# A change to a kernel

A Trainium2 kernel in raw Bass. Each change is traced through the code before it is run; then its result is given, and at the end why.

## The inputs

From the reference program:

~~~python
kernel_name = 'mk_adaln_d1_jaxref_r4_555c22'
~~~

The reference program's inputs, by name, type and shape:

~~~text
L0_attn_x: float32 [4, 512, 512]
L0_attn_Wq: float32 [512, 2048]
L0_attn_bq: float32 [2048]
L0_attn_Wk: float32 [512, 2048]
L0_attn_bk: float32 [2048]
L0_attn_Wv: float32 [512, 2048]
L0_attn_bv: float32 [2048]
L0_attn_Wo: float32 [2048, 512]
L0_attn_bo: float32 [512]
L0_ffn_gate_weight: float32 [8, 512]
L0_ffn_w_gate: float32 [8, 352, 512]
L0_ffn_w_up: float32 [8, 352, 512]
L0_ffn_w_down: float32 [8, 512, 352]
L0_ffn_sw_gate: float32 [704, 512]
L0_ffn_sw_up: float32 [704, 512]
L0_ffn_sw_down: float32 [512, 704]
L0_c: float32 [4, 512]
L0_wmod: float32 [512, 3072]
~~~

## The kernel

This version passes the check below. Parts that the changes do not touch are left out, as marked.

~~~python
from contextlib import ExitStack
import numpy as np
import concourse.bass as bass
from concourse import mybir
F32 = mybir.dt.float32
F32R = mybir.dt.float32r
I32 = mybir.dt.int32
U32 = mybir.dt.uint32
ALU = mybir.AluOpType
ACT = mybir.ActivationFunctionType
AX_X = mybir.AxisListType.X
P = 128
D = 512
DC = D // P
# ... lines 15 to 24 left out
E = 8
F = 352
FC = 3
FK = [P, P, F - 2 * P]
NX = E + 2
WG, WU, WD = 0, DC * F, 2 * DC * F
WE = 2 * DC * F + FC * D
NCH = 4 * NIT
CH = NX * WE // NCH
NSLOT = 2 * NT + E - 1
NB1 = 6
NB2 = NT - NB1
R0 = NT + NB1
Z0 = R0 + NSLOT
NJ = Z0 + NB2
# ... lines 40 to 43 left out
W0 = WE + DC * E
W1 = 2 * W0
C_SEED = 7
def h2_stored(b):
    return 16 * (2 + 2 * b)
# ... lines 49 to 54 stand in the diff
def out_banks(m):
    return [4, 5, 6, 7] if isinstance(m, int) and m == NIT - 1 else [1, 0, 1, 0]
ROUTES = [slice(0, NT - TT), slice(NT - TT, NT)]
ROW_AT = [r * (r + 1) // 2 * P for r in range(TT)]
# ... lines 59 to 71 left out
K_NO = {v: k for k, v in enumerate([v for v, (i, _) in enumerate(HALVES) if UNITS[i][0] == "k"])}
NK = len(K_NO)
Q_NO = {what: k for k, what in enumerate(
# ... lines 75 to 83 left out
assert MOD_DONE in K_NO and MOD_DONE > max(MOD_AFTER) + 2
# ... lines 85 to 95 left out
def chunks_of(p, b, first):
    if first:
        return 0, 2
    if isinstance(p, int) and p == HP - 1 and b:
        return 0, 0
    return (-2, 2, 7, 12)[b], (4, 5, 5, 4)[b]
def stage1_order(plain, half):
    plain(0)
    plain(1)
    half(0)
    plain(2)
    plain(3)
    for v in range(1, NV):
        half(v)
COEFS = [("iota", NT * E), ("keep", E * NT), ("edges", E * NT), ("one_e", E), ("tiles", NSLOT * E),
         ("lane", P), ("slot_tile", NOH), ("token", NT)]
COEF_AT = {name: sum(w for _, w in COEFS[:i]) for i, (name, _) in enumerate(COEFS)}
COEF_W = sum(w for _, w in COEFS)
def coefficients():
    e, t, j = np.arange(E), np.arange(NT), np.arange(NSLOT)
# ... lines 116 to 125 left out
    flat = np.concatenate([np.asarray(rows[name], np.float32) for name, _ in COEFS])
# ... lines 127 to 129 left out
def adaln_layer(nc, x, wq, bq, wk, bk, wv, bv, wo, bo, gate_t, wexp, c_t, wmod, ident_in, causal_in,
                tri_in, coef_in, out):
    ctx = ExitStack()
    with ctx:
# ... lines 134 to 143 left out
        wx_hi_d = dram("experts_hi", (P, NX * WE))
        wx_lo_d = dram("experts_lo", (P, NX * WE))
        rows_d = dram("ffn_rows", (N, D))
        y_d = dram("slot_results", (NSLOT * P, D))
        bank = [ctx.enter_context(nc.psum_tensor(f"bank{i}", [P, T], F32)) for i in range(8)]
# ... lines 149 to 181 left out
        mod_early = sbuf(s1m, "mod_early", [P, 2, DC, D])
# ... lines 183 to 263 left out
        xt_hi = sbuf(s3, "xt_hi", [P, 2, DC, P], F32R)
        xt_lo = sbuf(s3, "xt_lo", [P, 2, DC, P], F32R)
# ... lines 266 to 276 left out
        w_hi = sbuf(s3, "w", [P, W1 + W0 + WE], F32R)
        w_lo = w_hi[:, W0:]
        ht_hi = sbuf(s3, "ht_hi", [P, FC, P], F32R)
        ht_lo = sbuf(s3, "ht_lo", [P, FC, P], F32R)
# ... lines 281 to 296 left out
        ids = sbuf(s3, "slot_tokens", [P, NSLOT], U32)
        j_le = sbuf(s3, "j_le", [P, NSLOT, E])
        j_f = sbuf(s3, "j_f", [P, 6, NSLOT + 1])
        j_u = sbuf(s3, "j_u", [P, 3, NSLOT], U32)
        tab = sbuf(s3, "tab", [P, 6, NSLOT], I32)
        s3.close()
        g_hi, g_lo = (w[:, 0:WUA].rearrange("p (c n) -> p c n", c=DC)[:, :, F:WGA] for w in (w_hi, w_lo))
# ... lines 304 to 308 left out
        modw_ld = {0: sem("modw_ld0"), 3: sem("modw_ld_later"), 2: sem("modw_ld2")}
        modw_ld[4] = modw_ld[5] = modw_ld[3]
# ... lines 311 to 410 left out
        ht_ok = sem("ht_ok")
        y_full = sem("y_full")
        y_gb = sem("y_gb")
        y_add = sem("y_add")
        y_ev = sem("y_ev")
# ... lines 416 to 427 left out
        ids_ok = sem("slot_tokens_ok")
        g_ld = [sem(f"g_ld{i}") for i in range(TT)]
        f_w1 = sem("f_w1")
        tile_eq_ok = sem("tile_eq_ok")
        f_ok = sem("f_ok")
        out_st = sem("out_st")
        block = ctx.enter_context(nc.Block())
        def wait_apart(eng, *waits):
            waits = [(s, v if isinstance(v, int) else eng.to_reg(v)) for s, v in waits]
            eng.wait_ge(c_ld, 16)
            for s, v in waits:
                eng.wait_ge(s, v)
        def turned_bank(b, i):
            return (2 + i, 4 + i, 4 + i % 2, (4, 5, 6, 3)[i])[b]
# ... lines 442 to 458 left out
        wmod_v = wmod.rearrange("(c p) n -> p c n", p=P)
# ... lines 460 to 475 left out
        def _(sp):
            sp.dma_start(c_in[:, :, :], c_t.rearrange("(c p) b -> p c b", p=P)).then_inc(c_ld, 16)
            def mod_weights(m, to):
                sp.dma_start(to, wmod_v[:, :, m * D:(m + 1) * D]).then_inc(modw_ld[m], 16)
# ... lines 480 to 483 left out
            mod_weights(0, stage[0])
            for t in range(TT):
                sp.dma_start(x_in[:, t, :], x_t[:, t, :]).then_inc(x0_ld[t], 16)
            for k in range(2):
                sp.dma_start(stage[1][:, 2 * k:2 * k + 2, :], wmod_v[:, 2 * k:2 * k + 2, D:2 * D]).then_inc(mod1_ld[k], 16)
            sp.dma_start(ident[:, :], ident_in).then_inc(const_ld, 16)
            sp.dma_start(causal[:, :], causal_in).then_inc(const_ld, 16)
            sp.dma_start(bq_c[:, :], bq).then_inc(const_ld, 16)
# ... lines 492 to 499 stand in the diff
            sp.dma_start(xs[2], x_t[:, 2 * TT:3 * TT, :]).then_inc(x_ld[1], 16)
            sp.dma_start(xs[3], x_t[:, 3 * TT:4 * TT, :]).then_inc(x_ld[2], 16)
            raw_weights(1)
            sp.wait_ge(mod_full, 4)
            mod_weights(5, w_x)
# ... lines 505 to 509 left out
            def store_h(k):
                sp.wait_ge(hlo_ok, 2 * TT * (k + 1))
                for which, part in enumerate((h_hi, h_lo)):
                    sp.dma_start(h_d[k, which], part[:, (2 * k + 1) * DC:(2 * k + 1) * DC + 2, :].bitcast(F32))                      .then_inc(h_st, 16)
            def load_h(k):
                for which, part in enumerate((h_hi, h_lo)):
# ... lines 516 to 524 left out
            def half(v):
                i, s = HALVES[v]
                kind, pair = UNITS[i]
                if v in RAW:
                    sp.wait_ge(ul_ok, 2 * (RAW[v] - 2) + 1)
                    sp.wait_ge(sum_ok, 4 * (RAW[v] - 1))
                    raw_weights(RAW[v])
                if v == 4:
                    sp.wait_ge(mod_ev, MOD_EV[5])
                    mod_weights(4, w_x)
                b0, b1 = 2 * s, 2 * s + 1
                if kind == "q":
                    for ready, b, h, slot in (((half_ok, sum_count(v, C22)), b1, 1, 3),
                                              ((half_ok, sum_count(v, C11)), b0, 0, 0),
                                              ((half_ok, sum_count(v, C12)), b1, 0, 1),
                                              ((half_ok, sum_count(v, C21)), b0, 1, 2)):
                        sp.wait_ge(*ready)
                        store_q(b, pair * 2 + h, slot)
                else:
                    kv = K_NO[v]
                    for k, (done, count, b, h) in enumerate(((k22_ok, kv + 1, b1, 1), (kl_ok, 3 * kv + 1, b0, 0),
                                                             (kl_ok, 3 * kv + 2, b1, 0), (kl_ok, 3 * kv + 3, b0, 1))):
                        e = ring_slot(4 * kv + k)
                        sp.wait_ge(done, count)
                        sp.dma_start(k_d[pair * B + b, :, :, h, :], ring[e].bitcast(F32)).then_inc(k_st[e], 16)
                        if v == NV - 1 and k == 0:
                            first_loads()
                if v in MOD_AFTER:
                    store_mod(MOD_AFTER[v])
                if v == 3:
                    sp.dma_start(bo_b[:, :], bo.to_broadcast([P, D])).then_inc(bo_ld, 16)
                if v == NV - 3:
                    sp.wait_ge(w_full, 7 * (NV - 2))
                    sp.dma_start(wv_raw[:, :, :], wv_v[:, :, 0:2 * P]).then_inc(wv_ld, 16)
                    for e in range(3):
                        sp.wait_ge(k_st[e], 16 * ring_uses(e, 16))
                    sp.dma_start(k_even[:, :, :, :].bitcast(F32).rearrange("p k h t -> p (k h t)"), k_v[:, 0, :])\
                      .then_inc(k_ld[0], 16)
                    for s in range(4):
                        sp.wait_ge(q_st[s], 16 * len(Q_NO))
                    load_q(0, 0)
                if v == NV - 2:
                    load_h(0)
                    sp.wait_ge(wv_ok, 1)
                    sp.wait_ge(q_ld, 16)
                    sp.dma_start(q_early[:, :, :], q_v[:, 1, :, 0:64]).then_inc(q_ld, 16)
# ... lines 571 to 582 left out
            stage1_order(plain, half)
# ... lines 584 to 595 left out
            def store_h2(b, lo=0, hi=TT):
                sp.wait_ge(h2_ok, b * TT + hi)
                sp.dma_start(rows_t[:, b * TT + lo:b * TT + hi, :], h2[:, lo:hi, :]).then_inc(h2_st, 16)
# ... lines 599 to 602 left out
            def load_shared(k, at, end):
                src = slice(E * WE + at, E * WE + end)
                for w, wx_d in ((w_hi, wx_hi_d), (w_lo, wx_lo_d)):
                    if k == 0:
                        sp.dma_start(w[:, 0:WUA].bitcast(F32).rearrange("p (c n) -> p c n", c=DC)[:, :, 0:F],
                                     wx_d[:, src].rearrange("p (c n) -> p c n", c=DC)).then_inc(we_ld[k], 16)
                    else:
                        to = slice(at + DC * E, end + DC * E)
                        sp.dma_start(w[:, to].bitcast(F32), wx_d[:, src]).then_inc(we_ld[k], 16)
            def step(p, b, first, last):
                n = p * B + b
                tail = b - 1 if isinstance(p, int) and p == HP - 1 else -1
# ... lines 615 to 637 left out
                if b == 1 and not (isinstance(p, int) and p == HP - 1):
                    nxt = (p + 1) * 2 * P
                    sp.wait_ge(wv_ok, p + 1)
                    sp.dma_start(wv_raw[:, :, :], wv_v[:, :, bass.ds(nxt, 2 * P)]).then_inc(wv_ld, 16)
# ... lines 642 to 659 left out
                if last:
# ... lines 661 to 665 left out
                    sp.wait_ge(v_full, NIT * 2)
                    for k in range(2):
                        sp.wait_ge(ch_st[k], 16 * NCH)
                    load_shared(0, WG, WU)
# ... lines 670 to 678 stand in the diff
            load_xr(3)
            def load_w(e, s):
                sp.dma_start(w_hi[:, s * W1:s * W1 + WE].bitcast(F32), wx_hi_d[:, e * WE:(e + 1) * WE]).then_inc(w_ld[s], 16)
                sp.dma_start(w_lo[:, s * W1:s * W1 + WE].bitcast(F32), wx_lo_d[:, e * WE:(e + 1) * WE]).then_inc(w_ld[s], 16)
# ... lines 683 to 710 left out
            sp.wait_ge(y_full, NT)
            load_w(0, 0)
            for m in range(NT + 4, R0):
                load_xin(m)
            sp.wait_ge(tab_ok, 1)
            def routed(r, k):
                n = r + R0
                nxt = sp.value_load(tab[0:1, 3, bass.ds(r, 1)], min_val=1, max_val=E + 1)
                load = [sp.value_load(tab[0:1, 4 + s, bass.ds(r, 1)], min_val=0, max_val=1) for s in range(2)]
                if not (isinstance(r, int) and r == 0):
                    store_y(r - 1, (k + 1) % 2)
                wait_apart(sp, (y_full, n))
                for s in range(2):
                    with sp.If(load[s]):
                        sp.dma_start(w_hi[:, s * W1:s * W1 + WE].bitcast(F32), wx_hi_d[:, bass.ds(nxt * WE, WE)])\
                          .then_inc(w_ld[s], 16)
                        sp.dma_start(w_lo[:, s * W1:s * W1 + WE].bitcast(F32), wx_lo_d[:, bass.ds(nxt * WE, WE)])\
                          .then_inc(w_ld[s], 16)
            def store_y(r, s):
                sp.wait_ge(y_ev, r + 1)
# ... lines 731 to 733 left out
            with sp.Fori(1, NSLOT // 2) as j:
                for k in range(2):
                    routed(j * 2 + k, k)
            routed(NSLOT - 1, 0)
            store_y(NSLOT - 1, 0)
            for i, t in enumerate(GATHER):
# ... lines 740 to 743 left out
        def _(pool):
# ... lines 745 to 749 left out
            def sums(i):
# ... lines 751 to 755 left out
                pool.tensor_tensor(s_raw[:, 2], w11, w21, ALU.subtract).then_inc(sum_ok, 1)
                pool.wait_ge(sum_ok, k + 1)
                pool.tensor_tensor(s_raw[:, 1], s_raw[:, 0], w11, ALU.subtract).then_inc(sum_ok, 1)
                pool.wait_ge(sum_ok, k + 3)
                pool.tensor_tensor(s_raw[:, 3], w12, s_raw[:, 1], ALU.subtract).then_inc(sum_ok, 1)
# ... lines 761 to 773 left out
            def run(what, base):
                for k, (raw, hi, lo, waits, done) in enumerate(what):
                    wait_apart(pool, *waits)
                    pool.tensor_copy(hi, raw).then_inc(split_hi, 1)
                    pool.wait_ge(split_hi, base + (k + 1))
                    pool.tensor_tensor(lo, raw, hi.bitcast(F32), ALU.subtract).then_inc(done, 1)
            def half(v):
                if v in SUMS:
                    sums(SUMS[v])
                if v in K_NO:
                    if v == NV - 1:
                        pool.wait_ge(w_full, 7 * NV)
                        run([(q_in[:, 0], q_nat_hi[:, 0], q_nat_lo[:, 0], [(q_ld, 16)], q_ok),
                             (q_in[:, 1], q_nat_hi[:, 1], q_nat_lo[:, 1], [], q_ok)], 0)
                    for k, src in ((1, e1_s), (2, ct[0]), (3, ct[1])):
                        n = 4 * K_NO[v] + k
                        e = ring_slot(n)
                        pool.wait_ge(kh_ok, n + 1)
                        pool.tensor_tensor(ring[e][:, 1, :], src, ring[e][:, 0, :].bitcast(F32),
                                           ALU.subtract).then_inc(kl_ok, 1)
            def base_of(p, b, first):
                if isinstance(p, int) and p == HP - 1 and b:
# ... lines 796 to 799 left out
            stage1_order(lambda b: None, half)
# ... lines 801 to 813 left out
            def c_rows(b, t):
                row, n = h2[:, t, :], b * TT + t + 1
                pool.wait_ge(c_xa, n)
                pool.tensor_tensor(row, row, mods[:, b, 2, :], ALU.mult).then_inc(c_scaled, 1)
                pool.wait_ge(c_scaled, n)
                pool.tensor_tensor(row, row, mods[:, b, 1, :], ALU.add).then_inc(h2_ok, 1)
# ... lines 820 to 836 left out
            def step(p, b, first, last):
# ... lines 838 to 840 left out
                at_end = isinstance(p, int) and p == HP - 1
                tail = b - 1 if at_end else -1
                k = [base]
                def split(raw, hi, lo, waits, done):
                    run([(raw, hi, lo, waits, done)], k[0])
# ... lines 846 to 889 left out
                if tail == 1:
                    loaded(1)
                    c_pre(1, [0])
                    c_rows(0, 0)
                    c_rows(0, 1)
                    c_pre(1, range(1, TT))
                if tail == 2:
                    c_rows(0, 2)
                    c_rows(0, 3)
# ... lines 899 to 905 left out
            def add_y(t, n, s):
                wait_apart(pool, (y_gb, n + 1))
# ... lines 908 to 911 left out
            c_rows(1, 0)
            c_rows(1, 1)
# ... lines 914 to 953 left out
            def gather_x(r):
                n = r + R0
# ... lines 956 to 961 left out
            for n in range(NT + 3, R0 - 2):
# ... lines 963 to 965 left out
            def weights_ready(r):
                loads = [pool.value_load(tab[0:1, 1 + s, bass.ds(r, 1)], min_val=32, max_val=32 * E)
                         for s in range(2)]
                own = [] if isinstance(r, int) and r == 0 else [(w_ready, r)]
# ... lines 970 to 974 left out
            add_shared(R0 - 2)
            add_shared(R0 - 1)
            for r in range(2, NSLOT):
                if r + 1 < NSLOT:
                    gather_x(r + 1)
                weights_ready(r)
            for s in range(2):
                pool.wait_ge(y_st[s], 16 * ((NSLOT + 1 - s) // 2))
            for i, t in enumerate(GATHER):
                if i >= TT:
                    pool.wait_ge(*finished(i - TT))
                if i == 2:
                    pool.wait_ge(y_full, Z0 + 1)
                for c, rows in enumerate((xr, h2)):
                    pool.indirect_dma_start(
                        out=rows[:, i % TT, :], out_offset=None, in_=y_d,
                        in_offset=bass.IndirectOffsetOnAxis(ap=pos_i[:, c, t:t + 1], axis=0),
                        bounds_check=NSLOT * P - 1, oob_is_err=True).then_inc(g_ld[i % TT], 16)
        @block.scalar
        def _(act):
            act.wait_ge(c_ld, 16)
            act.activation(c_silu[:, :, :], c_in[:, :, :], ACT.Silu).then_inc(silu_c, 1)
            for m in range(2):
                act.wait_ge(mod_full, m + 1)
                act.activation(mod_row[m], bank[(6, 0)[m]][0:B, :], ACT.Copy).then_inc(mod_ev, 1)
# ... lines 1000 to 1009 left out
            def high(b, i):
                act.wait_ge(*hidden_ok(b, i))
                act.activation(h_hi[:, b * DC:(b + 1) * DC, i * P:(i + 1) * P], hr[:, b % 2, :, i * P:(i + 1) * P],
                               ACT.Copy).then_inc(hhi_ok, 1)
            def t_high(k, parts):
                for j in parts:
# ... lines 1016 to 1019 left out
                    act.activation(t_part(j, k, 0), t_raw(j), ACT.Copy).then_inc(t_hi_ok, 1)
            def unit_high(i):
# ... lines 1022 to 1027 left out
                act.activation(nat[0][s], raw[i % 2], ACT.Copy).then_inc(uh_ok, 1)
                act.wait_ge(sum_ok, 4 * i + 4)
                act.activation(s_w[0][s], s_raw, ACT.Copy).then_inc(uh_ok, 1)
# ... lines 1031 to 1045 left out
            act.activation(mod_raw, bank[7][32:32 + B, :], ACT.Copy)
            act.activation(mod_row[3], bank[6][0:B, :], ACT.Copy).then_inc(mod_ev, 1)
# ... lines 1048 to 1066 left out
            def bias_rows(b):
                act.activation(acc[:, b * TT:(b + 1) * TT, :], bo_b[:, :].unsqueeze(1).to_broadcast([P, TT, D]),
                               ACT.Copy).then_inc(acc_ok, 1)
            def half(v):
                i, s = HALVES[v]
                kind, pair = UNITS[i]
                if v:
                    act.wait_ge(half_ok, sum_count(v - 1, C11))
                    if v - 1 in K_NO:
                        act.wait_ge(kl_ok, 3 * K_NO[v - 1] + 1)
                else:
                    act.wait_ge(wq0_ok, 1)
                act.wait_ge(w_full, 7 * v + 1)
                act.activation(e1_s, bank[half_banks(v)[0]][:, :], ACT.Copy).then_inc(e1_ok, 1)
                if v in PREPARE:
                    unit_high(PREPARE[v])
                if v == 0:
                    batch(2)
                    act.wait_ge(mod_full, MOD_ORDER.index(5) + 1)
                    act.activation(mod_raw5, bank[7][0:B, :], ACT.Copy).then_inc(mod_ev, 1)
                if v == NV - 3:
                    act.wait_ge(bo_ld, 16)
                    act.wait_ge(ul_ok, 2 * NU)
                    bias_rows(0)
                if v == NV - 2:
                    act.activation(ln_rs0[:, 0, 0:1], ident[:, 0:1], ACT.Exp)
                if kind == "k":
                    for k, (done, src) in enumerate(((C22, g_s), (C11, e1_s), (C12, ct[0]), (C21, ct[1]))):
                        n = 4 * K_NO[v] + k
                        e = ring_slot(n)
                        if ring_uses(e, n):
                            act.wait_ge(k_st[e], 16 * ring_uses(e, n))
                        elif e == 3:
                            act.wait_ge(mod_st, 3 * 16)
                        elif n == 0:
                            act.wait_ge(t_ok, 8)
                        act.wait_ge(half_ok, sum_count(v, done))
                        act.activation(ring[e][:, 0, :], src, ACT.Copy).then_inc(kh_ok, 1)
            stage1_order(plain, half)
            stage1_over(act)
            def step(p, b, first, last):
# ... lines 1108 to 1120 left out
                def normalise(i, m):
                    h, rows = i // 3, S_PARTS[i % 3]
                    act.wait_ge(inv_ok, m * 6 + (i + 1))
                    for r in rows:
                        part = prob[:, h, ROW_AT[r]:ROW_AT[r] + (r + 1) * P]
                        ins = act.activation(part, part, ACT.Copy, scale=row_inv[:, h, r:r + 1])
                    ins.then_inc(p_ok, 1)
                def v_part(g):
# ... lines 1129 to 1131 left out
                    act.activation(v_hi[:, 2 * g:2 * g + 2, :], bank[g][:, :].rearrange("p (i n) -> p i n", i=2),
                                   ACT.Copy).then_inc(v_hi_ok, 1)
                def pt_part(h, g):
# ... lines 1135 to 1137 left out
                    act.activation(pt_hi[:, h, PT_AT[g]:PT_AT[g] + PT_LEN[g]], bank[PT_BANKS[g]][:, 0:PT_LEN[g]],
                                   ACT.Copy).then_inc(pt_hi_ok, 1)
                def o_part(h):
                    free = [(wo_full, n * TT)] if h == 0 and not first else []
                    wait_apart(act, *free, (o_full, n * 2 + (h + 1)))
# ... lines 1143 to 1162 left out
                else:
                    v_part(0)
                    if last:
                        c_rows(0, 0)
                    normalise(1, n)
                    for i in range(2, 5):
                        exps(i, n)
                        if last and i == 2:
                            c_rows(0, 1)
# ... lines 1172 to 1180 left out
                if last:
                    xt_part(0, 0)
                    c_rows(0, 2)
                if first:
                    for e in range(4):
                        act.wait_ge(k_st[e], 16 * ring_uses(e, 4 * NK))
# ... lines 1187 to 1198 stand in the diff
                act.wait_ge(c_seed, (b + 1) * C_SEED)
                if b:
                    act.wait_ge(h2_st, h2_stored(b - 1))
                act.activation(h2[:, t, :], acc[:, b * TT + t, :], ACT.Identity, scale=rstd[:, t:t + 1],
                               bias=nt1[:, t:t + 1]).then_inc(c_xa, 1)
            def xt_part(n, s):
                act.wait_ge(xt_full, n + 1)
                act.activation(xt_hi[:, s], bank[2][:, :].rearrange("p (c n) -> p c n", c=DC), ACT.Copy)\
                   .then_inc(xt_hi_ok, 1)
            walk_steps(act, step)
            def job(n, s, prev, nxt, tile=None, route=False):
                act.wait_ge(gt_full, n + 1)
                if route:
                    act.activation(lg[:, bass.ds(n, 1), :], bank[0][:, F:WGA].unsqueeze(1), ACT.Copy).then_inc(lg_ok, 1)
                act.activation(gate_s[:, s, :], bank[0][:, 0:F], ACT.Silu).then_inc(silu_ok, 1)
                if prev:
                    ht_part(n - 1)
                if nxt:
                    if not (isinstance(n, int) and n == 0):
                        act.wait_ge(up_full, n)
                    xt_part(n + 1, 1 - s)
                if tile is not None:
                    load_xin(n + 3, 1 - s, tile)
                if prev == "routed":
                    y_part(n - 1, 1 - s)
            def ht_part(m):
                act.wait_ge(ht_full, m + 1)
                for f in range(FC):
                    ins = act.activation(ht_hi[0:FK[f], f, :], bank[3][0:FK[f], f * P:(f + 1) * P], ACT.Copy)
                ins.then_inc(ht_hi_ok, 1)
            def y_part(m, s):
                act.wait_ge(y_full, m + 1)
                if not (isinstance(m, int) and m < R0 + 2):
                    act.wait_ge(y_st[s], (m - (R0 + s)) * 8)
                act.activation(y_sb[:, s, :], bank[4 + s][:, :], ACT.Copy).then_inc(y_ev, 1)
            def weigh_first(i):
                act.wait_ge(g_ld[i % TT], 32 * (i // TT + 1))
                act.activation(xr[:, i % TT, :], xr[:, i % TT, :], ACT.Copy,
# ... lines 1237 to 1243 left out
            for n in range(NT):
                job(n, n % 2, "shared" if n else None, n > 0, route=True)
                if n in ROWS_AT:
                    b, t = ROWS_AT[n]
                    c_rows(b, t)
                    c_rows(b, t + 1)
# ... lines 1250 to 1252 left out
            for n in range(NT, R0):
                job(n, n % 2, "shared", True)
            job(R0, 0, "shared", True)
            act.wait_ge(y_add, R0)
            job(R0 + 1, 1, "routed", True)
            for n in range(R0 + 2, Z0 - 3):
                job(n, n % 2, "routed", True)
            for n in range(Z0 - 3, Z0):
                job(n, n % 2, "routed", True, NB1 + n + 3 - Z0)
            for n in range(Z0, NJ):
                k = n - Z0
                job(n, n % 2, "routed" if k == 0 else "shared", n + 1 < NJ, NB1 + k + 3 if n + 3 < NJ else None)
# ... lines 1265 to 1267 left out
            ht_part(NJ - 1)
        @block.tensor
        def _(pe):
# ... lines 1271 to 1276 left out
                return ins
            pe.wait_ge(idle_ok, 1)
            for _ in range(4):
                pe.matmul(bank[5][:, :], q_out[:, 0, 0:P], q_out[:, 0, :], start=True, stop=True)
            pe.wait_ge(silu_c, 1)
# ... lines 1282 to 1288 stand in the diff
                    if m == 1 and c % 2 == 0:
                        pe.wait_ge(mod1_ld[c // 2], 16)
                    ins = pe.matmul(bank[to][0:B, :], c_silu[:, c, :], w[:, c, :], start=(c == 0), stop=(c == DC - 1))
                ins.then_inc(mod_full, 1)
            def transposes(b, i):
# ... lines 1294 to 1309 left out
                pe.wait_ge(mod_ev, m + 1)
                for c in range(DC):
                    ins = pe.transpose(bank[7][:, (m * DC + c) * B:(m * DC + c + 1) * B],
                                       mod_row[m][:, c * P:(c + 1) * P], ident[0:B, 0:B])
            ins.then_inc(modt_full, 1)
# ... lines 1315 to 1323 stand in the diff
                    if c == DC - 1:
                        ins.then_inc(mod_full, 1)
            PLAIN_FREE = [[None] * 4, [(q_ev, j + 1) for j in range(4)],
                          [reader(0, 2), reader(0, 3), reader(0, 4), (mod_ev, MOD_EV["raw5"])],
                          [reader(0, 5), reader(0, 6), (q_ev, 12), (q_ev, 9)]]
# ... lines 1329 to 1344 left out
            def half(v):
# ... lines 1346 to 1348 left out
                if v == 0:
                    free = [(mod_ev, 3), (modc_ok, 2)] + [(q_ev, 5 + j) for j in range(4)] + [reader(0, 0)]
                else:
                    free = []
                    for j in range(7):
                        m = 7 * (v - 1) + j - 8
                        free.append(reader(m // 7 + 1, m % 7) if m >= 0 else
# ... lines 1356 to 1363 left out
                def t_rows(j):
                    hi, lo = (t_part(j, s, which) for which in range(2))
                    return [(hi[:, c, :], lo[:, c, :]) for c in range(2)]
                def product(j, ws, ms):
                    if free[j]:
                        pe.wait_ge(*free[j])
# ... lines 1370 to 1399 left out
            stage1_order(plain, half)
            assert half_banks(NV - 1) == [7, 0, 1, 2, 4, 5, 3]
# ... lines 1402 to 1411 left out
            def step(p, b, first, last):
                n = p * B + b
                def scores(i, m, s):
# ... lines 1415 to 1424 left out
                    for r in rows:
# ... lines 1426 to 1428 left out
                        for k, (a, key) in enumerate(((q_hi, 0), (q_hi, 1), (q_lo, 0))):
# ... lines 1430 to 1432 left out
                def values(t):
# ... lines 1434 to 1440 left out
                    rows = slice(t * P, (t + 1) * P)
# ... lines 1442 to 1446 left out
                def turn(h):
                    pe.wait_ge(p_ok, n * 6 + (3 * h + 3))
                    for g, blocks in enumerate(PT_GROUPS):
# ... lines 1450 to 1460 left out
                def weigh(h):
                    if not first:
                        pe.wait_ge(o_ok, n * 2 + (h - 1))
                    for g, blocks in enumerate(PT_GROUPS):
                        pe.wait_ge(pt_ok, n * 6 + (3 * h + g + 1))
                        pe.wait_ge(v_ok, n * 2 + (1 if g == 0 else 2))
                        for k, at in blocks:
                            w = (TT - k) * P
                            cols = slice(PT_AT[g] + at, PT_AT[g] + at + w)
                            vals = slice(h * P, (h + 1) * P)
                            for q, (a, m) in enumerate(((v_hi, pt_hi), (v_hi, pt_lo), (v_lo, pt_hi))):
# ... lines 1472 to 1474 left out
                def project(i):
                    if not first:
                        free = [None, (v_ok, n * 2 + 1), (wo_add, n * TT - 3), (wo_add, n * TT - 2)][i]
                        out_tile(n - 1, p if b > 0 else p - 1, i, free)
# ... lines 1479 to 1517 left out
            def turn_rows(n, s, rows_in):
                pe.wait_ge(*rows_in)
                if not (isinstance(n, int) and n == 0):
# ... lines 1521 to 1524 left out
            def loaded(m, s, gathered):
                if gathered or isinstance(m, int) and R0 <= m < Z0:
                    return xg_ld[s], (m - R0 - s) * 8 + 16
                if isinstance(m, int) and m >= Z0:
                    return xin_ld[s], R0 * 8 + (m - Z0) // 2 * 16 + 16
                return xin_ld[s], (m - s) * 8 + 16
            walk_steps(pe, step)
            def half(n, s, wofs, which, route):
                if which == 0:
                    pe.wait_ge(xt_ok, n + 1)
                if not (isinstance(n, int) and n == 0):
                    pe.wait_ge((silu_ok, mid_ok)[which], n)
                at = (WG, WUA if route else WU)[which]
                width = WGA if route and which == 0 else F
                mm3(bank[which][:, 0:width],
                    [(xt_hi[:, s, c, :], xt_lo[:, s, c, :], w_hi[:, wcol(wofs, at + c * width, width)],
                      w_lo[:, wcol(wofs, at + c * width, width)]) for c in range(DC)])\
                    .then_inc((gt_full, up_full)[which], 1)
            def wcol(wofs, at, width):
                if isinstance(wofs, int):
                    return slice(wofs + at, wofs + at + width)
                return bass.ds(wofs + at, width)
            def turn_mid(m, s):
                pe.wait_ge(mid_ok, m + 1)
                if not (isinstance(m, int) and m == 0):
                    pe.wait_ge(ht_ok, m)
                for f in range(FC):
# ... lines 1552 to 1557 stand in the diff
                    pe.wait_ge(*free)
                mm3(bank[4 + s][:, :],
                    [(ht_hi[0:FK[f], f, :], ht_lo[0:FK[f], f, :], w_hi[0:FK[f], wcol(wofs, at + f * D, D)],
                      w_lo[0:FK[f], wcol(wofs, at + f * D, D)]) for f in range(FC)]).then_inc(y_full, 1)
            def job(n, s, wofs, prev_ofs, route=False, prev=True, nxt=True, free=None, up_ld=None, prev_at=WD,
                    gathered=False, amid=None, ahead=None):
                half(n, s, wofs, 0, route)
                if up_ld:
                    pe.wait_ge(*up_ld)
                if prev:
                    turn_mid(n - 1, 1 - s)
                half(n, s, wofs, 1, route)
                if amid:
                    amid()
                if nxt:
                    turn_rows(n + 1, 1 - s, loaded(n + 1, 1 - s, gathered))
                if ahead:
                    ahead()
                if prev:
                    down(n - 1, 1 - s, prev_ofs, free, prev_at)
            def last_out(i, h):
                for k, (a, w) in enumerate(((o_hi, wo_hi), (o_hi, wo_lo), (o_lo, wo_hi))):
# ... lines 1580 to 1594 left out
            half(0, 0, 0, 0, True)
            pe.wait_ge(we_ld[1], 32)
            half(0, 0, 0, 1, True)
            pe.wait_ge(wo_add, NIT * TT)
            job(1, 1, 0, 0, route=True, free=(we_ld[2], 32), prev_at=WDA)
            job(2, 0, 0, 0, route=True, prev_at=WDA)
            job(3, 1, 0, 0, route=True, free=(y_gb, 1), prev_at=WDA)
            with pe.Fori(2, NT // 2) as j:
                for k in range(2):
                    job(j * 2 + k, k, 0, 0, route=True, free=(y_gb, j * 2 + (k - 2)), prev_at=WDA)
# ... lines 1605 to 1614 left out
            job(NT, 0, W1, 0, free=(y_gb, NT - 2), prev_at=WDA)
# ... lines 1616 to 1621 left out
            for n in range(NT + 1, R0):
                job(n, n % 2, W1, W1, free=(y_gb, n - 2),
# ... lines 1624 to 1630 left out
            def next_offset(r):
                if r < NSLOT:
                    at.append(offset(r))
            for r in range(NSLOT):
                n = r + R0
                pe.wait_ge(w_ready, r + 1)
                job(n, r % 2, at[r], at[r - 1] if r else W1, free=(y_gb, n - 2) if r < 3 else (y_ev, r - 2),
# ... lines 1638 to 1648 stand in the diff
            def link(ins):
                dc[0] += 1
                ins.then_inc(dchain, 1)
                dve.wait_ge(dchain, dc[0])
# ... lines 1653 to 1673 left out
            def normalise(b):
# ... lines 1675 to 1681 left out
                for i in range(TT):
                    dve.tensor_scalar(xs[b][:, i, :], xs[b][:, i, :], ln_mv[:, b, i, 0:1], rstd[:, i:i + 1],
                                      ALU.subtract, ALU.mult).then_inc(xn_ok, 1)
# ... lines 1685 to 1693 left out
            def h_low(b, i):
                dve.wait_ge(hhi_ok, b * TT + (i + 1))
                to = (slice(None), slice(b * DC, (b + 1) * DC), slice(i * P, (i + 1) * P))
                dve.tensor_tensor(h_lo[to], hr[:, b % 2, :, i * P:(i + 1) * P], h_hi[to].bitcast(F32), ALU.subtract)\
                    .then_inc(hlo_ok, 1)
            def t_sums(k):
                h11, h21, h12, h22 = hr[:, 0, 0:2], hr[:, 0, 2:4], hr[:, 1, 0:2], hr[:, 1, 2:4]
                dve.wait_ge(hlo_ok, 2 * TT * (k + 1))
                dve.tensor_tensor(h12, h12, h11, ALU.subtract).then_inc(t_sum, 1)
                dve.wait_ge(t_sum, 4 * k + 1)
                dve.tensor_tensor(h22, h22, h12, ALU.subtract).then_inc(t_sum, 1)
                dve.wait_ge(t_sum, 4 * k + 2)
                dve.tensor_tensor(h11, h22, h11, ALU.subtract).then_inc(t_sum, 1)
                dve.tensor_tensor(h21, h21, h22, ALU.subtract).then_inc(t_sum, 1)
                dve.wait_ge(t_sum, 4 * k + 4)
            def t_low(k, parts):
                for j in parts:
                    dve.wait_ge(t_hi_ok, 4 * k + (2, 3, 4, 1).index(j) + 1)
                    dve.tensor_tensor(t_part(j, k, 1), t_raw(j), t_part(j, k, 0).bitcast(F32),
                                      ALU.subtract).then_inc(t_ok, 1)
            def unit_low(i):
                s = (i + 1) % 2
                dve.wait_ge(uh_ok, 2 * i + 1)
                dve.tensor_tensor(nat[1][s], raw[i % 2], nat[0][s].bitcast(F32), ALU.subtract).then_inc(ul_ok, 1)
            def sums_low(i):
                s = (i + 1) % 2
                dve.wait_ge(uh_ok, 2 * i + 2)
                dve.tensor_tensor(s_w[1][s], s_raw, s_w[0][s].bitcast(F32), ALU.subtract).then_inc(ul_ok, 1)
# ... lines 1722 to 1732 left out
            dve.tensor_tensor(wq0_lo, stage[2], wq0_hi.bitcast(F32), ALU.subtract).then_inc(wq0_ok, 1)
# ... lines 1734 to 1746 left out
            def half(v):
# ... lines 1748 to 1756 left out
                def free(slot):
# ... lines 1758 to 1777 left out
                free(3)
# ... lines 1779 to 1786 left out
                free(0)
                dve.wait_ge(w_full, 7 * v + 5)
                total(d11, p2, ba, e1_s)
                if kind == "k":
# ... lines 1791 to 1793 left out
                    dve.tensor_tensor(ring[e][:, 1, :], g_s, ring[e][:, 0, :].bitcast(F32),
                                      ALU.subtract).then_inc(k22_ok, 1)
                free(1)
# ... lines 1797 to 1801 left out
                free(2)
# ... lines 1803 to 1809 left out
                if v == NV - 2:
                    dve.wait_ge(wv_ld, 16)
                    link(dve.tensor_copy(wv_hi[:, :, :], wv_raw[:, :, :]))
                    dve.tensor_tensor(wv_lo[:, :, :], wv_raw[:, :, :], wv_hi[:, :, :].bitcast(F32), ALU.subtract)\
# ... lines 1814 to 1828 left out
            stage1_order(plain, half)
            stage1_over(dve)
            def low(dst, src, hi, bias, done):
                if bias is None:
                    dve.tensor_tensor(dst, src, hi.bitcast(F32), ALU.subtract).then_inc(done, 1)
                else:
                    dve.scalar_tensor_tensor(out=dst, in0=src, scalar=bias, in1=hi.bitcast(F32),
                                             op0=ALU.add, op1=ALU.subtract).then_inc(done, 1)
            def step(p, b, first, last):
                n = p * B + b
                def maxima(i, m):
# ... lines 1840 to 1856 left out
                    cols = slice(rows[0], rows[-1] + 1)
                    dve.tensor_scalar(neg_max[:, h, cols], row_max[:, h, cols], -SCALE, None,
                                      ALU.mult).then_inc(s_neg, 1)
                def invert(i, m):
                    h, rows = i // 3, S_PARTS[i % 3]
                    dve.wait_ge(s_exp, m * 6 + (i + 1))
                    cols = slice(rows[0], rows[-1] + 1)
# ... lines 1864 to 1868 left out
                def pt_part(h, g):
                    dve.wait_ge(pt_hi_ok, n * 6 + (3 * h + g + 1))
                    cols = slice(PT_AT[g], PT_AT[g] + PT_LEN[g])
# ... lines 1872 to 1878 left out
                norm2 = isinstance(p, int) and p == HP - 1 and b == 2
# ... lines 1880 to 1957 left out
            def gate_columns():
                dve.wait_ge(const_ld, 16 * 8)
                link(dve.tensor_copy(g_hi[:, :, :], g_raw[:, :, :]))
                dve.tensor_tensor(g_lo[:, :, :], g_raw[:, :, :], g_hi[:, :, :].bitcast(F32), ALU.subtract)\
                    .then_inc(g_ok, 1)
            def xt_part(n, s):
                dve.wait_ge(xt_hi_ok, n + 1)
                low(xt_lo[:, s], bank[2][:, :].rearrange("p (c n) -> p c n", c=DC), xt_hi[:, s], None, xt_ok)
            walk_steps(dve, step)
            def ht_part(m):
                dve.wait_ge(ht_hi_ok, m + 1)
                for f in range(FC):
                    ins = dve.tensor_tensor(ht_lo[0:FK[f], f, :], bank[3][0:FK[f], f * P:(f + 1) * P],
                                            ht_hi[0:FK[f], f, :].bitcast(F32), ALU.subtract)
                ins.then_inc(ht_ok, 1)
            def gb_row(b):
                return mods[:, bass.ds(b, 1), 3, :]
            def y_part(m, s, b):
                dve.wait_ge(y_full, m + 1)
                if not (isinstance(m, int) and m < 2):
                    dve.wait_ge(y_add, m - 1)
                dve.tensor_tensor(y_sb[:, s, :].unsqueeze(1), bank[4 + s][:, :].unsqueeze(1),
                                  gb_row(b), ALU.mult).then_inc(y_gb, 1)
            def job(n, s, prev, nxt, b_prev=None, after_xt=None, after_mid=None, after_ht=None):
                if prev:
                    ht_part(n - 1)
                if after_ht:
                    after_ht()
                dve.wait_ge(up_full, n + 1)
                dve.wait_ge(silu_ok, n + 1)
                if not (isinstance(n, int) and n < 2):
                    dve.wait_ge(ht_full, n - 1)
                dve.tensor_tensor(h_mid[:, s, :], gate_s[:, s, :], bank[1][:, 0:F], ALU.mult).then_inc(mid_ok, 1)
                if after_mid:
                    after_mid()
                if nxt:
                    xt_part(n + 1, 1 - s)
                if after_xt:
                    after_xt()
                if prev == "shared":
                    y_part(n - 1, 1 - s, b_prev)
# ... lines 1999 to 2009 left out
            def shared_job(n, after_xt=None, after_mid=None, after_ht=None):
                job(n, n % 2, "shared" if n else None, n > 0, b_prev=(n - 1) % NT // TT, after_xt=after_xt,
                    after_mid=after_mid, after_ht=after_ht)
            for n in range(NT - 4):
                b = {2: 2, 6: 3}.get(n)
# ... lines 2015 to 2024 left out
            def less_max(tiles):
                dve.wait_ge(lg_ok, tiles.stop)
                link(dve.tensor_reduce(r1[:, 0, tiles], lg[:, tiles, :], AX_X, ALU.max))
                dve.tensor_tensor(ra[:, tiles, :], lg[:, tiles, :], bt(r1[:, 0, tiles], tiles),
                                  ALU.subtract).then_inc(rt_sub, 1)
# ... lines 2030 to 2069 left out
            def first_tiles():
                link(dve.tensor_tensor_scan(e1[:, 2, :], cf("one_e", E), e1[:, 1, :], 0.0, ALU.mult, ALU.add))
                link(dve.tensor_tensor(e1[:, 3, :], e1[:, 2, :], e1[:, 1, :], ALU.subtract))
                link(dve.tensor_tensor(cum_et[:, :, :], cum_et[:, :, :], cnt_et[:, :, :], ALU.subtract))
# ... lines 2074 to 2094 left out
            def lanes(c, half_):
                tiles = slice(half_ * (NT // 2), (half_ + 1) * (NT // 2))
# ... lines 2097 to 2100 left out
            def slot_tokens():
                dve.wait_ge(ids_full, 1)
                dve.tensor_copy(ids[:, :], bank[6][:, 0:NSLOT]).then_inc(ids_ok, 1)
            def begun():
                tiles = cf("tiles", NSLOT * E, "p (j e) -> p j e", dict(e=E))
                first_ = e1[:, 3, :].unsqueeze(1).to_broadcast([P, NSLOT, E])
# ... lines 2107 to 2114 left out
            def table():
# ... lines 2116 to 2118 left out
                link(dve.tensor_tensor(j_f[:, 4, 1:], count, j_f[:, 0, 0:NSLOT], ALU.subtract))
                link(dve.tensor_scalar(tab[:, 0, :], j_f[:, 3, 1:], -1.0, 1.0, ALU.mult, ALU.add))
                link(dve.tensor_tensor(j_f[:, 5, 1:], count, odd, ALU.subtract))
# ... lines 2122 to 2125 left out
                dve.tensor_tensor(tab[:, 4, :], j_f[:, 4, 1:], tab[:, 5, :], ALU.subtract).then_inc(tab_ok, 1)
# ... lines 2127 to 2160 left out
            job(R0, 0, "shared", True, b_prev=(R0 - 1 - NT) // TT)
            job(R0 + 1, 1, "routed", True)
            for n in range(R0 + 2, Z0):
                job(n, n % 2, "routed", True)
# ... lines 2165 to 2170 left out
            def add_last(i):
                a = h2[:, i % TT, :]
                k = GATHER[i] - NB1
                dve.wait_ge(y_full, Z0 + k + 1)
                dve.tensor_tensor(a, a, bank[4 + (Z0 + k) % 2][:, :], ALU.add).then_inc(y_gb, 1)
                dve.wait_ge(y_gb, R0 + k + 1)
# ... lines 2177 to 2186 left out
            for n in range(Z0, NJ - 1):
                k = n - Z0
                job(n, n % 2, "routed", True)
# ... lines 2190 to 2192 left out
            job(NJ - 1, (NJ - 1) % 2, "routed", False)
# ... lines 2194 to 2197 left out
            ht_part(NJ - 1)
            both(NT - 2)
            dve.wait_ge(y_full, NJ)
            link(dve.tensor_tensor(a, bank[4 + (NJ - 1) % 2][:, :], gb, ALU.mult))
            dve.tensor_tensor(acc[:, NT - 1, :], acc[:, NT - 1, :], a, ALU.add).then_inc(f_ok, 1)
def _experts(w_gate, w_up, w_down, sw_gate, sw_up, sw_down):
    out = np.zeros((P, NX, WE), w_gate.dtype)
    for e in range(NX):
        if e < E:
            g, u, d = w_gate[e], w_up[e], w_down[e]
        else:
            part = slice((e - E) * F, (e - E + 1) * F)
# ... lines 2210 to 2243 left out
~~~

## The check

Each version is built for the chip and then run in the instruction-level simulator with its race detector on. The run must end, and the outputs must be finite and agree with the reference within bounds. A version can fail by a data race, a semaphore race, a deadlock, NaN or inf, wrong values, a read of memory that it has not written, or a refusal by the build. The simulator fills memory that was never written with NaN and refuses most reads of bytes that still belong to an earlier tile.

## Change 1, to the kernel above

~~~diff
--- before.py
+++ after.py
@@ -49,6 +49,7 @@
 SCALE = float(1.0 / np.sqrt(np.float32(P)))
 MASKED = -(2.0 ** 100)
 EPS = 1e-5
+assert NJ % 2 == 1
 assert CH * NCH == NX * WE and NSLOT % 2 == 1 and R0 % 2 == 0 and NB1 % 2 == 0 and F == sum(FK)
 GATHER = [t for k in range(NB1) for t in (NB1 + k, k)] + list(range(2 * NB1, NT))
 TOKENS_AT = [NT + 3, NT + 4]
@@ -492,8 +493,10 @@
             sp.dma_start(bk_c[:, :], bk).then_inc(const_ld, 16)
             sp.dma_start(bv_c[:, :], bv).then_inc(const_ld, 16)
             sp.dma_start(stage[2], wq_v[:, :, 0:D]).then_inc(wq0_ld, 16)
-            mod_weights(3, mod_early[:, 0])
-            mod_weights(2, mod_early[:, 1])
+            for half_, done in enumerate((modw_ld[3], modw_ld[2])):
+                chunks_ = slice(2 * half_, 2 * half_ + 2)
+                for k, m in enumerate((3, 2)):
+                    sp.dma_start(mod_early[:, k, chunks_, :], wmod_v[:, chunks_, m * D:(m + 1) * D]).then_inc(done, 16)
             sp.dma_start(xs[1], x_t[:, TT:2 * TT, :]).then_inc(x_ld[0], 16)
             sp.wait_ge(mod_full, 1)
             raw_weights(0)
@@ -670,9 +673,9 @@
                     load_xr(tail)
                     load_shared(1, WU, WD)
                     store_h2(0, 2, TT)
+                    load_shared(2, WD, WE)
                     sp.wait_ge(h2_st, 32)
                     load_xin(2)
-                    load_shared(2, WD, WE)
                     load_xin(3)
             walk_steps(sp, step)
             load_mods(3)
@@ -1187,12 +1190,12 @@
                 o_part(0)
                 if not last:
                     exps(0, n + 1)
-                else:
-                    c_rows(0, 3)
                 o_part(1)
                 if not last:
                     exps(1, n + 1)
                     normalise(0, n + 1)
+                else:
+                    c_rows(0, 3)
             def load_xin(m, s, tile):
                 act.dma_start(xin[:, s, :].unsqueeze(1), rows_t[:, bass.ds(tile, 1), :]).then_inc(xin_ld[s], 16)
             def c_rows(b, t):
@@ -1282,7 +1285,7 @@
             MOD_FREE = {3: (mod_ev, 1), 2: (modc_ok, 2), 5: reader(0, 1), 4: (s_exp, 3)}
             def mod_piece(m, w, to):
                 if m != 1:
-                    pe.wait_ge(modw_ld[m], {5: 32, 4: 48}.get(m, 16))
+                    pe.wait_ge(modw_ld[m], {5: 48, 4: 64}.get(m, 16))
                 if m in MOD_FREE:
                     pe.wait_ge(*MOD_FREE[m])
                 for c in range(DC):
@@ -1315,9 +1318,10 @@
             for i in range(1, TT):
                 transposes(0, i)
             for m in (3, 2):
-                pe.wait_ge(modw_ld[m], 16)
                 pe.wait_ge(*MOD_FREE[m])
             for c in range(DC):
+                if c % 2 == 0:
+                    pe.wait_ge(modw_ld[(3, 2)[c // 2]], 32)
                 for k in range(2):
                     ins = pe.matmul(bank[6 + k][32 * k:32 * k + B, :], c_silu[:, c, :], mod_early[:, k, c, :],
                                     start=(c == 0), stop=(c == DC - 1))
@@ -1552,6 +1556,12 @@
                     ins = pe.transpose(bank[3][0:FK[f], f * P:(f + 1) * P],
                                        h_mid[:, s, f * P:f * P + FK[f]], ident[:, :])
                 ins.then_inc(ht_full, 1)
+            def down_chunks(m, s, chunks_):
+                for f in chunks_:
+                    for k, (a, w) in enumerate(((ht_hi, w_hi), (ht_hi, w_lo), (ht_lo, w_hi))):
+                        ins = pe.matmul(bank[4 + s][:, :], a[0:FK[f], f, :], w[0:FK[f], wcol(0, WD + f * D, D)],
+                                        start=(f == 0 and k == 0), stop=(f == FC - 1 and k == 2))
+                return ins
             def down(m, s, wofs, free, at=WD):
                 pe.wait_ge(ht_ok, m + 1)
                 if free:
@@ -1638,11 +1648,20 @@
                     gathered=r + 1 < NSLOT, ahead=lambda: next_offset(r + 1))
             pe.wait_ge(w_ld[0], 32 * (E // 2 + 1))
             job(Z0, 1, 0, at[NSLOT - 1], free=(y_ev, NSLOT - 2))
-            for n in range(Z0 + 1, NJ):
+            for n in range(Z0 + 1, NJ - 1):
                 k = n - Z0
-                job(n, n % 2, 0, 0, nxt=n + 1 < NJ, free=(y_ev, NSLOT + k - 2) if k < 3 else (y_gb, R0 + k - 2))
-            turn_mid(NJ - 1, (NJ - 1) % 2)
-            down(NJ - 1, (NJ - 1) % 2, 0, (y_gb, R0 + NB2 - 2))
+                job(n, n % 2, 0, 0, free=(y_ev, NSLOT + k - 2) if k < 3 else (y_gb, R0 + k - 2))
+            half(NJ - 1, 0, 0, 0, False)
+            turn_mid(NJ - 2, 1)
+            half(NJ - 1, 0, 0, 1, False)
+            pe.wait_ge(ht_ok, NJ - 1)
+            pe.wait_ge(y_gb, R0 + NB2 - 3)
+            down_chunks(NJ - 2, 1, [0])
+            turn_mid(NJ - 1, 0)
+            down_chunks(NJ - 2, 1, [1, 2]).then_inc(y_full, 1)
+            pe.wait_ge(ht_ok, NJ)
+            pe.wait_ge(y_gb, R0 + NB2 - 2)
+            down_chunks(NJ - 1, 0, range(FC)).then_inc(y_full, 1)
         @block.vector
         def _(dve):
             dc = [0]
~~~

### Trace

1. The diff, hunk by hunk.
   - Constants: adds `assert NJ % 2 == 1`.
   - SP start: `mod_early` is loaded as two chunk halves. Half 0 of m=3 and m=2 increments `modw_ld[3]`; half 1 of both increments `modw_ld[2]`.
   - SP last step: `load_shared(2, WD, WE)` moves ahead of `wait_ge(h2_st, 32)` and `load_xin(2)`.
   - ACT last step: `c_rows(0, 3)` moves from before `o_part(1)` to after it.
   - PE `mod_piece`: thresholds for m=5 and m=4 become 48 and 64.
   - PE modulation for m=3, 2: one wait of 32 per chunk pair, inside the c loop.
   - PE: new `down_chunks`, which touches `ht_hi`, `ht_lo`, `w_hi`, `w_lo` and bank 4+s.
   - PE tail: job 70 is unrolled, and down(69) is cut around `turn_mid(NJ - 1, 0)`.

2. Constants. The NIT*TT and NT forms fit B=4 and TT=4, so NT=16. Then NSLOT = 32+7 = 39, R0 = 22, Z0 = 61, NB2 = 10, NJ = 71. The new assert holds. NJ-1 = 70 uses slot 0, and NJ-2 = 69 uses slot 1.

3. Are the `mod_early` loads complete before they are read? At c=0, PE waits `modw_ld[3] >= 32`. That is both half 0 DMAs, so chunks 0 and 1 of k=0 and k=1 have landed. At c=2 it waits `modw_ld[2] >= 32`, which is both half 1 DMAs. Source and destination slices are both [P, 2, 512], and together the four cover all of the tile.

4. Can another increment meet the 32? `modw_ld[4]` and `modw_ld[5]` are the same semaphore as `modw_ld[3]`. SP issues m=5 only after `sp.wait_ge(mod_full, 4)`. The fourth increment comes from the c=3, k=1 matmul, behind both waits, so the m=5 DMA cannot fill the 32. Totals are then 32+16 = 48 for m=5 and 64 for m=4, matching the new dictionary. m=0 has its own semaphore at 16.

5. Does the earlier `load_shared(2)` lose a guard? `store_h2(0, 2, TT)` still stands before it, with `sp.wait_ge(h2_ok, b * TT + hi)`, which is 4. The fourth `h2_ok` comes from Pool's `c_rows(0, 3)`, which waits `c_xa >= 4`, which ACT gives in its own `c_rows(0, 3)`. ACT is by then past `xt_part(0, 0)` (`xt_full >= 1`) and, after the move, past `o_part(1)`, which waits `o_full` for h=1. PE's `weigh(1)` of the last step is thus complete before the load. What is dropped is the completion of the h2 stores, which read `h2`, and whatever wait `load_xin(2)` holds. The aliases of `w` and the body of `load_xin` are left out. A slot-0 wait on `xt_full` 1 would be covered by ACT's order.

6. Can the ACT move deadlock? `o_part(1)` needs `o_full` at n*2+2. In `weigh(1)`, the printed waits are `o_ok` n*2, which is the previous step's, then `pt_ok` and `v_ok`. None needs `c_xa` 4. Pool's `c_rows(0, 3)` merely waits longer. The remaining lines of that step are left out, and no printed line closes a cycle.

7. Tail loop. `range(Z0 + 1, NJ - 1)` is 62..69. At n=62, k=1, free is `(y_ev, 38)` as before. At n=65, k=4, it is `(y_gb, 24)`. At n=69, k=8, it is `(y_gb, 28)`, and `nxt` defaults to True, so rows of job 70 are turned into slot 0. Old code had `nxt` true there too.

8. Counts of the unrolled job. `half(70, 0, 0, 0, False)` waits `xt_ok` 71 and `silu_ok` 70. `turn_mid(69, 1)` waits `mid_ok` 70 and `ht_ok` 69. Then `wait_ge(ht_ok, NJ - 1)` is 70, the value old `down(69)` used. `y_gb` R0+7 = 29 equals the old R0+k-2 at k=9. `y_full` rises to 70 after chunks [1, 2] and 71 at the end, as before.

9. Are the new matmuls legal? For slot 1 the output is bank 5. `start` occurs only at f=0, k=0 and `stop` only at f=2, k=2. The transposes between go to bank 3, and the Trainium skill's PSUM page confines a `first_mm` clear to the bank written, so the open sum in bank 5 survives. Contraction partitions 128, 128 and 96 agree on both operands.

10. Is `ht_hi` still stable while down(69) reads it? It is declared `[P, FC, P]`, with no slot dimension, and so is `ht_lo`. PE's order is now: chunk 0 of down(69), `turn_mid(70, 0)`, chunks 1 and 2 of down(69). `turn_mid` ends with `ins.then_inc(ht_full, 1)`, making 71. ACT's `ht_part(70)` waits `act.wait_ge(ht_full, m + 1)`, which is 71, and then writes `ht_hi[0:FK[f], f, :]` for f = 0, 1, 2. No wait on the consuming matmuls stands in that function.

11. Before the change, all of down(69) preceded `turn_mid(70)` on PE, and matmuls complete in program order, so `ht_full` 71 certified that the reads were over. Now it certifies only chunk 0. Six matmuls reading `ht_hi` and `ht_lo` chunks 1 and 2 for job 69 come after the increment. ACT's writes of f=1 and f=2 have no order against them.

12. Could something else order them? `turn_mid(70)` itself waits `ht_ok` 70, which is about the previous values. ACT's job 70 waits `gt_full` 71 and runs `ht_part(69)`, both earlier than the cut. DVE's `ht_part(70)` waits `ht_hi_ok` 71 and overwrites `ht_lo`, with the same gap. Only a wait on `y_full` 70 would close it. ACT's last `y_part` is in job 61, far below 70. Three ACT lines before `ht_part(NJ - 1)` and four DVE lines are left out; no printed line carries such a wait, and the old order needed none.

13. `down_chunks(70, 0, range(FC))` waits `ht_ok` 71 and `y_gb` 30, the old counts, so it reads settled values.

14. Weighing. Modulation loads, thresholds and counts close. The shared weight move is covered by `h2_ok` as far as printed. The split of down(69) around `turn_mid(70)` publishes `ht_full` 71 too early for single-buffered `ht_hi` and `ht_lo`. The forecast is that the race detector reports ACT's write of `ht_hi` chunk 1 or 2 against PE's read of it. Wrong values could also follow, but the unordered access is met first.

Verdict before the run: it fails with a data race (chance of passing: 10 in 100).

### Result

The version failed with a data race.

~~~text
RaceCondition: Single-core race (core 0)
WRITE(ht_hi) without proper synchronization with prior op READ(ht_hi) which is PE instruction #8809, but this WRITE is only synchronized with PE instructions through #8807.
Prior Instruction I-17276 :  PE Matmult out=[dt.float32@bank5_set:[[512, 128], [1, 512]]] in=[dt.float32r@w_set+7712:[[17504, 128], [1, 512]], dt.float32r@ht_hi_set+128:[[384, 128], [1, 128]]] start_tensor_calc=False stop_tensor_calc=False tile_size=(128, 128) tile_position=(0, 0) 
Current Instruction I-5278 : ACT Activation out=[dt.float32r@ht_hi_set+128:[[384, 128], [1, 128]]] in=[dt.float32@bank3_set+128:[[512, 128], [1, 128]], 0, 1, 0] func=ActivationFunctionType.Copy 
~~~

## Trying a fix

Steps 10 to 12 found this: ACT's f=1 copy (`ht_hi_set+128`) races PE #8809, chunk 1 against `w_lo` (`w_set+7712`), issued after #8807. ACT must wait `y_full` 70 before f=1; DVE's `ht_lo` writes then follow through `ht_hi_ok`, and the split stays.

~~~diff
--- before.py
+++ after.py
@@ -1228,4 +1228,6 @@
                 act.wait_ge(ht_full, m + 1)
                 for f in range(FC):
+                    if f == 1 and isinstance(m, int) and m == NJ - 1:
+                        act.wait_ge(y_full, NJ - 1)
                     ins = act.activation(ht_hi[0:FK[f], f, :], bank[3][0:FK[f], f * P:(f + 1) * P], ACT.Copy)
                 ins.then_inc(ht_hi_ok, 1)
~~~

`y_full` 70 comes from the last matmul of chunks 1 and 2, so every old read precedes ACT's f=1 write, and DVE follows by `ht_hi_ok` 71. Chunk 0 was read before `ht_full` 71. PE needs nothing from ACT between that increment and `y_full` 70, so no cycle forms. The increment to 71 follows `ht_ok` 71 and hence the new wait. A fault hidden elsewhere, in lines left out, remains the smaller risk. Chance of passing: 90 in 100.

The patched version passed the check.

The pass confirms that the wait orders ACT's f=1 and f=2 writes and, through `ht_hi_ok`, DVE's; the patched version was not run on a chip. It cures the fault and gives up the overlap of those writes with chunks 1 and 2; ACT's f=0 copy stays free. "ACT must wait" is too narrow: PE could instead raise `ht_full` after chunk 2. No hunk of the change was tested alone.

## Why change 1 failed

The rule comes from the code and the message: a write to a single buffer must be ordered after the earlier reads of the bytes that it replaces, between two engines by a wait or a chain of waits. Before the change all of `down` for job NJ-2 preceded the increment of `ht_full`, so the one wait in ACT's `ht_part` was enough.

The Trainium skill's overview says the engines run in parallel and that unsynchronised access to the same memory is a real hazard. A chip could therefore feed overwritten values to job NJ-2's sum; whether its timing would do so is not run.

The trace in hindsight. The forecast was right. Steps 10 and 11 decided it, and hold. Step 2's NT=16 is inferred, since the defining lines are left out; NJ = 4*NT + 7 is odd for any NT. Steps 5, 6 and 12 lean on left-out lines. The message settles step 12 for ACT: nothing there orders the write. Step 12's "Only a wait on `y_full` 70 would close it" is too narrow, since an increment of `ht_full` behind the reads would close it too. Its `ht_lo` gap on DVE is not named by the message, and the four DVE lines left out before `ht_part(NJ - 1)` could hold a wait that closes it, so it stays open; the new wait covers it through `ht_hi_ok`. The pass of the patched version shows that the modulation loads, the moved `load_shared` and the moved `c_rows(0, 3)` together satisfy the check.

To carry over. When an instruction that signals a buffer's next writer is moved into the middle of the group reading that buffer, check which reads still come after the increment, and whether the buffer has a second copy.
